# A change to a kernel

A Trainium2 kernel in Tile. Each change is traced through the code before it is run; then its result is given, and at the end why.

## The inputs

From the reference program:

~~~python
kernel_name = 'mk_conv_seq_d2_conv_nchw128_3ca195'
~~~

The reference program's inputs, by name, type and shape:

~~~text
x: float32 [32, 128, 56, 56]
L0_conv_dw_kernel: float32 [128, 1, 7, 7]
L0_conv_dw_bias: float32 [128]
L0_conv_ln_gamma: float32 [128]
L0_conv_ln_beta: float32 [128]
L0_conv_Wg: float32 [128, 8]
L0_conv_bg: float32 [8]
L0_conv_W1: float32 [8, 128, 512]
L0_conv_b1: float32 [8, 512]
L0_conv_W2: float32 [8, 512, 128]
L0_conv_b2: float32 [8, 128]
L0_conv_layer_scale: float32 [128, 1, 1]
L1_conv_w1: float32 [8, 128]
L1_conv_b1: float32 [8]
L1_conv_g1: float32 [8]
L1_conv_be1: float32 [8]
L1_conv_m1: float32 [8]
L1_conv_v1: float32 [8]
L1_conv_wh: float32 [128, 8]
L1_conv_bh: float32 [128]
L1_conv_ww: float32 [128, 8]
L1_conv_bw: float32 [128]
L1_conv_wc: float32 [128, 128, 3, 3]
L1_conv_bc: float32 [128]
L1_conv_g2: float32 [128]
L1_conv_be2: float32 [128]
L1_conv_m2: float32 [128]
L1_conv_v2: float32 [128]
~~~

## The kernel

This version passes the check below. Parts that the changes do not touch are left out, as marked.

~~~python
from contextlib import ExitStack
import concourse.bass as bass
import concourse.tile as tile
from concourse import mybir
from concourse.masks import make_identity
from concourse._compat import with_exitstack
F32 = mybir.dt.float32
I32 = mybir.dt.int32
U16 = mybir.dt.uint16
F16 = mybir.dt.float16
AF = mybir.ActivationFunctionType
ALU = mybir.AluOpType
AX = mybir.AxisListType
PSUM = bass.MemoryType.PSUM
DRAM = bass.MemoryType.DRAM
N, C, H, W = 32, 128, 56, 56
HW = H * W
T = N * HW
E = 8
CAP = int(1.25 * T / E)
FF = 4 * C
P = 128
NT = T // P
NPAIR = N // 2
TPP = 2 * HW // P
ST = -(-CAP // P)
BLK = 4
CHUNKS = (0, 4, 12, 20, 28, -(-ST // BLK))
NC_ = len(CHUNKS) - 1
CB = 8
RW = C + E + 1
KB = 8
VB = 2
WIN = 2 * H - 1
def bc(ap, shape):
    return ap.to_broadcast(shape)
@with_exitstack
def moe_conv_then_coordatt_kernel(ctx: ExitStack, tc: tile.TileContext, a: dict, out: bass.AP):
    nc = tc.nc
    def after(ins, other):
        tc.add_manual_dep(ins, other.name, mybir.DependencyInfo(mybir.DependencyClass.Sync, mybir.DependencyReason.DATA),
                          reason="the rows that all experts write")
    dram = ctx.enter_context(tc.tile_pool(name="dram", bufs=1, space=DRAM))
    y_d = dram.tile([N, C, HW], F32, name="y_d")
    xn_d = dram.tile([T + P, RW], F32, name="xn_d")
    acc_d = dram.tile([2 * T + E * ST * P, RW], F32, name="acc_d")
    const = ctx.enter_context(tc.tile_pool(name="const", bufs=1))
    def load(name, shape, src, eng=None):
        t = const.tile(list(shape), F32, name=name)
        (eng or nc.sync).dma_start(t, src)
        return t
    ident = const.tile([P, P], F32, name="ident")
    make_identity(nc, ident)
    zeros = const.tile([P, RW], F32, name="zeros")
    nc.gpsimd.memset(zeros, 0.0)
    none = const.tile([P, 1], F32, name="none")
    nc.gpsimd.memset(none, -1.0)
    nc.scalar.dma_start(xn_d[T : T + P, 0 : RW - 1], zeros[:, 0 : RW - 1])
    nc.scalar.dma_start(xn_d[T : T + P, RW - 1 : RW], none)
    gamma_c = load("gamma_c", [C, 1], a["ln_gamma"])
    beta_c = load("beta_c", [C, 1], a["ln_beta"])
    gamma_bc = load("gamma_bc", [P, C], a["ln_gamma"].rearrange("c x -> x c").partition_broadcast(P))
    wg = load("wg", [C, E], a["Wg"])
    bg_bc = load("bg_bc", [P, E], a["bg"].partition_broadcast(P))
    proj = const.tile([C, C + E], F32, name="proj")
    nc.vector.tensor_scalar(proj[:, 0:C], ident, -1.0 / C, None, ALU.add)
    logit_c = const.tile([P, E], F32, name="logit_c")
    with tc.tile_pool(name="setup", bufs=1) as sp, tc.tile_pool(name="setup_ps", bufs=1, space=PSUM) as spp:
        wgg = sp.tile([C, E], F32, name="wgg")
        nc.vector.tensor_scalar(wgg, wg, gamma_c, None, ALU.mult)
        pw = spp.tile([C, E], F32, name="pw")
        nc.tensor.matmul(pw, lhsT=proj[:, 0:C], rhs=wgg, start=True, stop=True)
        nc.vector.tensor_copy(proj[:, C : C + E], pw)
        beta_w = sp.tile([C, P], F32, name="beta_w")
        nc.vector.tensor_copy(beta_w, bc(beta_c, [C, P]))
        pb = spp.tile([P, E], F32, name="pb")
        nc.tensor.matmul(pb, lhsT=beta_w, rhs=wg, start=True, stop=True)
        nc.vector.tensor_tensor(logit_c, pb, bg_bc, ALU.add)
    with ExitStack() as st:
        cp1 = st.enter_context(tc.tile_pool(name="dwc", bufs=1))
        xp = st.enter_context(tc.tile_pool(name="dwx", bufs=3))
        wp = st.enter_context(tc.tile_pool(name="dww", bufs=3))
        yp = st.enter_context(tc.tile_pool(name="dwy", bufs=3))
        pp = st.enter_context(tc.tile_pool(name="dwp", bufs=8, space=PSUM))
        G = P // 2
        z49 = cp1.tile([P, TPP, RW], F32, name="z49")
        nc.gpsimd.memset(z49, 0.0)
        dwb = cp1.tile([P, C], F32, name="dwb")
        nc.sync.dma_start(dwb, a["dw_bias"].rearrange("c h -> (c h)").unsqueeze(0).partition_broadcast(P)
                          .rearrange("p x c -> p (x c)"))
        taps = a["dw_kernel"]
        NB = 4
        NI = N // NB
        bands = [cp1.tile([P, 7, G], F32, name=f"band_{k}") for k in range(3)]
        for t in bands:
            nc.gpsimd.memset(t, 0.0)
        for cp in range(C // 2):
            hk = wp.tile([P, 7, H], F32, tag="hk", name=f"hk{cp}")
            xt = xp.tile([P, N, W], F32, tag="xt", name=f"xt{cp}")
            band = bands[cp % 3]
            for c in range(2):
                rows = slice(c * G, c * G + H)
                src = bass.AP(taps.tensor, taps.offset + (2 * cp + c) * 7 * WIN, [[1, H], [WIN, 7], [1, H]])
                nc.sync.dma_start(hk[rows], src)
                nc.sync.dma_start(xt[rows], a["x"][:, 2 * cp + c].rearrange("n h w -> h n w"))
                nc.gpsimd.tensor_copy(band[rows, :, 0:H], hk[rows, :, ::-1])
            yt = yp.tile([P, 2, N // 2, W], F32, tag="yt", name=f"yt{cp}")
            for b in range(NB // 2):
                acc = [pp.tile([P, NI, W], F32, tag="acc", name=f"acc{cp}_{b}_{c}") for c in range(2)]
                for n, dw in enumerate((3, 0, 1, 2, 4, 5, 6)):
                    s = dw - 3
                    lo, hi = max(0, -s), W - max(0, s)
                    for half in range(2):
                        im = slice(half * N // 2 + b * NI, half * N // 2 + (b + 1) * NI)
                        for c in range(2):
                            rows = slice(c * G, c * G + H)
                            nc.tensor.matmul(
                                acc[c][half * G : (half + 1) * G, :, lo:hi],
                                lhsT=band[rows, dw, :],
                                rhs=xt[rows, im, lo + s : hi + s],
                                start=(n == 0),
                                stop=(n == 6),
                            )
                for c in range(2):
                    ch = c * (C // 2) + cp
                    dst = yt[:, c, b * NI : (b + 1) * NI, :]
                    if c == 0:
                        nc.scalar.activation(dst, acc[c], AF.Identity, bias=dwb[:, ch : ch + 1])
                    else:
                        nc.vector.tensor_scalar(dst, acc[c], dwb[:, ch : ch + 1], None, ALU.add)
            for half in range(2):
                for c in range(2):
                    nc.scalar.dma_start(
                        y_d[half * N // 2 : (half + 1) * N // 2, 2 * cp + c, :].rearrange("n (h w) -> h n w", h=H),
                        yt[half * G : half * G + H, c],
                    )
            if cp % 4 == 3:
                r0 = T + cp // 4 * TPP * P
                nc.scalar.dma_start(acc_d[r0 : r0 + TPP * P, :].rearrange("(p t) c -> p t c", p=P), z49)
    pr_stack = ExitStack()
    prp = pr_stack.enter_context(tc.tile_pool(name="prp", bufs=1))
    prio = prp.tile([P, E, NT], F32, name="prio")
    with ExitStack() as st:
        yp = st.enter_context(tc.tile_pool(name="lny", bufs=2))
        cp1 = st.enter_context(tc.tile_pool(name="lnc", bufs=3))
        xp = st.enter_context(tc.tile_pool(name="lnx", bufs=4))
        sp = st.enter_context(tc.tile_pool(name="lns", bufs=3))
        pp = st.enter_context(tc.tile_pool(name="lnp", bufs=8, space=PSUM))
        halves = ((0, TPP // 2), (TPP // 2, TPP))
        U = TPP - TPP // 2
        rank_e = sp.tile([P, E], F32, name="rank_e", bufs=1)
        for e in range(E):
            nc.gpsimd.memset(rank_e[:, e : e + 1], float(E - e))
        one_u = sp.tile([P, U], F32, name="one_u", bufs=1)
        nc.gpsimd.memset(one_u, 1.0)
        all_e = sp.tile([P, U], F32, name="all_e", bufs=1)
        nc.gpsimd.memset(all_e, float(E))
        yts = {}
        class Unit:
            def __init__(self, i, h):
                self.i, self.h = i, h
                self.j0, self.j1 = halves[h]
                self.n = self.j1 - self.j0
                self.nm = f"{i}_{h}"
            def tile(self, pool, tag, shape=None):
                t = pool.tile(shape or [P, U], F32, tag=tag, name=f"{tag}{self.nm}")
                return t[:, 0 : self.n]
            def over_tokens(self, x):
                return bc(x.unsqueeze(1), [P, self.n, E])
            def over_experts(self, x):
                return bc(x.unsqueeze(2), [P, self.n, E])
            def centre(self):
                if self.h == 0:
                    for i in range(len(yts), min(self.i + 2, NPAIR)):
                        yt = yp.tile([C, 2, HW], F32, tag="yt", name=f"lnyt{i}")
                        nc.sync.dma_start(yt, y_d[2 * i : 2 * i + 2].rearrange("n c f -> c n f"))
                        yts[i] = yt.rearrange("c n f -> c (n f)").rearrange("c (p j) -> c j p", j=TPP)
                yf = yts[self.i]
                self.cen = self.tile(cp1, "cen", [P, U, C + E])
                self.var = self.tile(sp, "var")
                if self.h == 1:
                    self.sq = cp1.tile([P, U, C], F32, tag="sqs", name=f"sqs{self.nm}", bufs=1)[:, 0 : self.n]
                for g in range(0, self.n, 3):
                    m = min(3, self.n - g)
                    ps = pp.tile([P, 3, C + E], F32, tag="ps", name=f"lnps{self.nm}_{g}")
                    for j in range(m):
                        nc.tensor.matmul(ps[:, j, :], lhsT=yf[:, self.j0 + g + j, :], rhs=proj, start=True, stop=True)
                    nc.scalar.copy(self.cen[:, g : g + m, :], ps[:, 0:m, :])
                    if self.h == 0:
                        for j in range(m):
                            sq = sp.tile([P, C], F32, tag="sq", name=f"sq{self.nm}_{g}_{j}")
# ... lines 192 to 194 left out
            def spread(self):
                self.rstd = self.tile(sp, "rstd")
                if self.h == 1:
                    nc.vector.tensor_reduce(self.var, self.sq, AX.X, ALU.add)
                nc.gpsimd.tensor_scalar(self.var, self.var, 1.0 / C, 1e-6, ALU.mult, ALU.add)
                nc.gpsimd.tensor_tensor(self.rstd, self.var, bc(mhalf, [P, self.n]), ALU.pow)
            def normalise(self):
                n = self.n
                self.row = self.tile(xp, "xn", [P, U, RW])
                xn = self.row[:, :, 0:C]
                rstd = self.rstd
                for j in range(n):
                    nc.vector.scalar_tensor_tensor(xn[:, j, :], self.cen[:, j, 0:C], rstd[:, j : j + 1], gamma_bc,
                                                   ALU.mult, ALU.mult)
                l = self.tile(sp, "lgs", [P, U, E])
                nc.vector.tensor_tensor(l, self.cen[:, :, C : C + E], self.over_experts(rstd), ALU.mult)
                nc.vector.tensor_tensor(l, l, self.over_tokens(logit_c), ALU.add)
                t = self.tile(sp, "gt", [P, U, E])
                self.oh = [self.tile(sp, f"oh{k}", [P, U, E]) for k in range(2)]
                self.m = [self.tile(sp, f"m{k}") for k in range(2)]
                self.first, second = self.tile(sp, "first"), self.tile(sp, "second")
                for k in range(2):
                    nc.vector.tensor_reduce(self.m[k], l, AX.X, ALU.max)
                    nc.vector.tensor_tensor(t, l, self.over_experts(self.m[k]), ALU.is_equal)
                    nc.vector.tensor_tensor(t, t, self.over_tokens(rank_e), ALU.mult)
                    mx = (self.first, second)[k]
                    nc.vector.tensor_reduce(mx, t, AX.X, ALU.max)
                    nc.vector.tensor_tensor(self.oh[k], self.over_tokens(rank_e), self.over_experts(mx), ALU.is_equal)
                    if k == 0:
                        nc.vector.scalar_tensor_tensor(l, self.oh[0], -3.0e38, l, ALU.mult, ALU.add)
                nc.vector.tensor_tensor(self.m[1], self.m[1], self.m[0], ALU.subtract)
            def exp(self):
                nc.scalar.activation(self.m[1], self.m[1], AF.Exp)
            def gates(self):
                n, mx, w0, w1 = self.n, self.m[1], self.tile(sp, "w0"), self.tile(sp, "w1")
                one = one_u[:, 0:n]
                t = self.tile(sp, "gt2", [P, U, E])
                nc.vector.tensor_tensor(mx, mx, one, ALU.min)
                nc.vector.tensor_tensor(w0, mx, one, ALU.add)
                nc.vector.reciprocal(w0, w0)
                nc.vector.scalar_tensor_tensor(w0, w0, 0.5, one, ALU.max, ALU.min)
                nc.vector.tensor_tensor(w1, mx, w0, ALU.mult)
                row, oh = self.row, self.oh
                nc.vector.tensor_tensor(row[:, :, C : C + E], oh[0], self.over_experts(w0), ALU.mult)
                nc.vector.tensor_tensor(t, oh[1], self.over_experts(w1), ALU.mult)
                nc.vector.tensor_tensor(row[:, :, C : C + E], row[:, :, C : C + E], t, ALU.add)
                nc.vector.scalar_tensor_tensor(row[:, :, C + E : RW], self.first.unsqueeze(2), -1.0,
                                               all_e[:, 0:n].unsqueeze(2), ALU.mult, ALU.add)
                nc.vector.tensor_tensor(oh[1], oh[0], oh[1], ALU.add)
                cols = slice(self.i * TPP + self.j0, self.i * TPP + self.j1)
                nc.vector.tensor_tensor(prio[:, :, cols].rearrange("p e t -> p t e"), oh[1], self.over_experts(w0), ALU.mult)
                rows = slice(self.i * TPP * P, (self.i + 1) * TPP * P)
                for d in (xn_d, acc_d):
                    nc.sync.dma_start(d[rows, :].rearrange("(p j) c -> p j c", p=P)[:, self.j0 : self.j1, :], row)
        mhalf = sp.tile([P, 1], F32, name="mhalf", bufs=1)
        nc.gpsimd.memset(mhalf, -0.5)
        units = [Unit(i, h) for i in range(NPAIR) for h in range(2)]
        for k in range(len(units) + 2):
            if k < len(units):
                units[k].centre()
            if k >= 2:
                units[k - 2].exp()
            if 1 <= k <= len(units):
                units[k - 1].normalise()
            if k < len(units):
                units[k].spread()
            if k >= 2:
                units[k - 2].gates()
    with ExitStack() as st:
        rc = st.enter_context(tc.tile_pool(name="rc", bufs=1))
        sp = st.enter_context(tc.tile_pool(name="rts", bufs=2))
        rpp = st.enter_context(tc.tile_pool(name="rtp", bufs=1, space=PSUM))
        ones = rc.tile([P, P], F32, name="ones")
        nc.gpsimd.memset(ones, 1.0)
        ones_h = rc.tile([P, P], F16, name="ones_h")
        nc.gpsimd.memset(ones_h, 1.0)
        ones_t = rc.tile([P, NT], F16, name="ones_t")
        nc.gpsimd.memset(ones_t, 1.0)
        before = rc.tile([P, P], F32, name="before")
        nc.gpsimd.affine_select(out=before, in_=ones, compare_op=ALU.is_gt, fill=0.0,
                                base=0, pattern=[[1, P]], channel_multiplier=-1)
        before_h = rc.tile([P, P], F16, name="before_h")
        nc.vector.tensor_copy(before_h, before)
        behind_h = rc.tile([P, P], F16, name="behind_h")
        nc.gpsimd.affine_select(out=before, in_=ones, compare_op=ALU.is_gt, fill=0.0,
                                base=0, pattern=[[-1, P]], channel_multiplier=1)
        nc.vector.tensor_copy(behind_h, before)
        ii = rc.tile([P, ST], I32, name="ii")
        iota_h = rc.tile([P, ST], F32, name="iota_h")
        nc.gpsimd.iota(ii, pattern=[[1, ST]], base=0, channel_multiplier=0)
        nc.vector.tensor_copy(iota_h, ii)
        kk = rc.tile([P, KB], I32, name="kk")
        iota_k = rc.tile([P, KB], F32, name="iota_k")
        nc.gpsimd.iota(kk, pattern=[[1, KB]], base=0, channel_multiplier=0)
        nc.vector.tensor_copy(iota_k, kk)
        pk = rc.tile([P, KB], F32, name="pk")
        nc.gpsimd.iota(kk, pattern=[[P, KB]], base=0, channel_multiplier=1)
        nc.vector.tensor_copy(pk, kk)
        pcol = pk[:, 0:1]
        spare = rc.tile([P, ST], F32, name="spare")
        nc.vector.tensor_scalar(spare, iota_h, float(P), float(T), ALU.mult, ALU.add)
        nc.vector.tensor_scalar(spare, spare, pcol, None, ALU.add)
        to_come = rc.tile([1, NC_], F32, name="to_come")
        for c in range(NC_):
            nc.gpsimd.memset(to_come[:, c : c + 1], float(BLK * P * (1 - CHUNKS[c]) - 1))
        most = rc.tile([1, NC_], F32, name="most")
        for c in range(NC_):
            nc.gpsimd.memset(most[:, c : c + 1], float(BLK * P * (CHUNKS[c + 1] - CHUNKS[c] + 1) - 1))
        first = rc.tile([P, 1], F32, name="first")
        nc.vector.tensor_copy(first, spare[:, 0:1])
        shift = rc.tile([P, 1], F32, name="shift")
        nc.vector.tensor_scalar(shift, pcol, -float(P), None, ALU.add)
        junk = rc.tile([P, NT], F32, name="junk")
        class Routing:
            def __init__(self, n):
                t = lambda name, shape, dt: rc.tile(list(shape), dt, name=f"{name}_r{n}")
                self.cnt = t("cnt", [P, 1], F32)
                self.mid = t("mid", [P, 1], F32)
                self.enough = t("enough", [P, 1], F32)
                self.thr = t("thr", [P, 1], F32)
                self.room = t("room", [P, 1], F32)
                self.eq = t("eq", [P, NT], F16)
                self.run = t("run", [P, NT], F16)
                self.nth = t("nth", [P, NT], F32)
                self.keep = t("keep", [P, NT], F16)
                self.gone = t("gone", [P, NT], F16)
                self.n = t("n", [P, 1], F16)
                self.bi = t("bi", [P, 1], I32)
                self.lo = t("lo", [P, 1], I32)
                self.left = t("left", [1, NC_], F32)
                self.room_l = t("room_l", [P, 1], F32)
                self.h0 = t("h0", [P, 1], F32)
                self.v = t("v", [P, KB * P], U16)
                self.bit = t("bit", [P, P + NT], U16)
                self.dist = t("dist", [P, KB * P], F16)
                self.full = t("full", [P, KB * P], F16)
                self.hk = t("hk", [P, KB], F32)
                self.hot = t("hot", [P, 2, KB, ST], F16)
                self.q = t("q", [P, ST], F32)
                self.qi = t("qi", [P, ST], I32)
                self.a = t("a", [P, ST], F32)
                self.pair = t("pair", [P, ST], F32)
                self.beyond = t("beyond", [P, ST], F32)
                self.ps = rpp.tile([P, 2, ST], F32, name=f"ps_r{n}")
            def steps(self, e, idx):
                r, out = self, []
                tot = r.ps[:, 0, 0:1]
                def step(f):
                    out.append(f)
                def count(op, scalar):
                    nc.vector.tensor_scalar(junk, prio[:, e, :], scalar, None, op, ALU.add, accum_out=r.cnt)
                    nc.tensor.matmul(tot, lhsT=ones, rhs=r.cnt, start=True, stop=True)
                for b in range(1, 25):
                    @step
                    def _(b=b):
                        if b == 1:
                            nc.vector.memset(r.thr, 0.5)
                        else:
                            nc.vector.tensor_scalar(r.enough, tot, float(CAP), 2.0 ** (1 - b), ALU.is_ge, ALU.mult)
                            nc.vector.tensor_tensor(r.thr, r.thr, r.enough, ALU.add)
                        nc.vector.tensor_scalar(r.mid, r.thr, 2.0**-b, None, ALU.add)
                        count(ALU.is_ge, r.mid)
                @step
                def _():
                    nc.vector.tensor_scalar(r.enough, tot, float(CAP), 2.0**-24, ALU.is_ge, ALU.mult)
                    nc.vector.tensor_tensor(r.thr, r.thr, r.enough, ALU.add)
                    count(ALU.is_gt, r.thr)
                by_pair = r.run.rearrange("p (i j) -> p i j", j=TPP)
                @step
                def _():
                    nc.vector.tensor_scalar(r.room, tot, -1.0, float(CAP) + 0.5, ALU.mult, ALU.add)
                    nc.vector.tensor_scalar(r.eq, prio[:, e, :], r.thr, None, ALU.is_equal)
                    nc.vector.tensor_tensor_scan(r.run, ones_t, r.eq, 0.0, ALU.mult, ALU.add)
                    pre = r.ps[:, 0, 0:NPAIR]
                    nc.tensor.matmul(pre, lhsT=before_h, rhs=by_pair[:, :, TPP - 1], start=True, stop=False)
                    nc.tensor.matmul(pre[:, 1:NPAIR], lhsT=behind_h, rhs=by_pair[:, 0 : NPAIR - 1, TPP - 1],
                                     start=False, stop=True)
                @step
                def _():
                    nc.vector.tensor_tensor(r.nth.rearrange("p (i j) -> p i j", j=TPP), by_pair,
                                            bc(r.ps[:, 0, 0:NPAIR].unsqueeze(2), [P, NPAIR, TPP]), ALU.add)
                @step
                def _():
                    nc.vector.scalar_tensor_tensor(r.keep, r.nth, r.room, r.eq, ALU.is_le, ALU.mult)
                @step
                def _():
                    nc.vector.scalar_tensor_tensor(r.keep, prio[:, e, :], r.thr, r.keep, ALU.is_gt, ALU.add)
                @step
                def _():
                    nc.vector.tensor_tensor_scan(r.gone, ones_t, r.keep, 0.0, ALU.add, ALU.subtract)
                    nc.vector.tensor_scalar(r.n, r.gone[:, NT - 1 : NT], -1.0, float(NT), ALU.mult, ALU.add)
                    nc.tensor.matmul(r.ps[:, 0, 0:1], lhsT=before_h, rhs=r.n, start=True, stop=True)
                    nc.tensor.matmul(r.ps[:, 0, 1:2], lhsT=ones_h, rhs=r.n, start=True, stop=True)
                @step
                def _():
                    base = r.ps[:, 0, 0:2]
                    nc.vector.tensor_copy(r.bi, base[:, 0:1])
                    nc.vector.tensor_copy(idx[2], base[0:1, 1:2])
                    nc.vector.tensor_scalar(r.left, to_come, base[0:1, 1:2], 0.0, ALU.add, ALU.max)
                    nc.vector.tensor_tensor(idx[3], r.left, most, ALU.min)
                    nc.vector.tensor_scalar(idx[3], idx[3], (BLK * P).bit_length() - 1, None, ALU.logical_shift_right)
                    nc.vector.tensor_scalar(r.lo, r.bi, P - 1, None, ALU.bitwise_and)
                    nc.vector.tensor_scalar(r.bi, r.bi, 7, None, ALU.logical_shift_right)
                    nc.vector.tensor_scalar(r.room_l, r.lo, -1.0, float(P), ALU.mult, ALU.add)
                    nc.vector.tensor_copy(r.h0, r.bi)
                @step
                def _():
                    nc.vector.memset(r.v[:, P + NT : KB * P], 0)
                    nc.vector.scalar_tensor_tensor(r.v[:, P : P + NT], r.gone, r.room_l, r.keep, ALU.add, ALU.mult)
                W_ = P + NT
                for b in range(10):
                    @step
                    def _(b=b):
                        s, v, bit = 1 << b, r.v, r.bit
                        if b == 0:
                            nc.vector.memset(v[:, 0:P], 0)
                        nc.vector.tensor_scalar(bit, v[:, 0:W_], b, 1, ALU.logical_shift_right, ALU.bitwise_and)
                        nc.vector.tensor_tensor(bit, bit, v[:, 0:W_], ALU.mult)
                        nc.vector.tensor_tensor(v[:, 0:W_], v[:, 0:W_], bit, ALU.subtract)
                        nc.vector.tensor_tensor(v[:, 0 : W_ - s], v[:, 0 : W_ - s], bit[:, s:W_], ALU.add)
                @step
                def _():
                    nc.vector.tensor_copy(r.dist, r.v)
                    nc.vector.tensor_scalar(r.full, r.v, 0, None, ALU.is_gt)
                    nc.vector.tensor_scalar(r.hk, iota_k, r.h0, None, ALU.add)
                @step
                def _():
                    nc.vector.tensor_tensor(r.hot[:, 0], bc(iota_h.unsqueeze(1), [P, KB, ST]),
                                            bc(r.hk.unsqueeze(2), [P, KB, ST]), ALU.is_equal)
                @step
                def _():
                    nc.vector.tensor_tensor(r.hot[:, 1], r.hot[:, 0], bc(pk.unsqueeze(2), [P, KB, ST]), ALU.mult)
                @step
                def _():
                    for g, src in enumerate((r.dist, r.full)):
                        for k in range(KB):
                            nc.tensor.matmul(r.ps[:, g, :], lhsT=src[:, k * P : (k + 1) * P], rhs=r.hot[:, g, k, :],
                                             start=(k == 0), stop=(k == KB - 1))
                @step
                def _():
                    nc.vector.tensor_copy(r.q, r.ps[:, 1, :])
                    nc.vector.tensor_copy(r.qi, r.ps[:, 1, :])
                    nc.vector.tensor_scalar(r.qi, r.qi, P - 1, None, ALU.bitwise_and)
                    nc.vector.tensor_tensor(r.q, r.ps[:, 0, :], r.q, ALU.add)
                @step
                def _():
                    q, pair = r.q, r.pair
                    nc.vector.tensor_copy(r.a, r.qi)
                    nc.vector.tensor_tensor(q, q, r.a, ALU.subtract)
                    nc.vector.tensor_scalar(q, q, shift, None, ALU.add)
                    nc.vector.tensor_scalar(pair, q, -float(TPP // 2), 1.0 / TPP, ALU.add, ALU.mult)
                    nc.vector.tensor_scalar(pair, pair, float(3 << 22), -float(3 << 22), ALU.add, ALU.add)
                    nc.vector.scalar_tensor_tensor(q, pair, float(TPP * (P - 1)), q, ALU.mult, ALU.add)
                @step
                def _():
                    a = r.a
                    nc.vector.scalar_tensor_tensor(a, a, float(TPP), r.q, ALU.mult, ALU.add)
                    nc.vector.tensor_tensor(a, a, spare, ALU.subtract)
                    nc.vector.scalar_tensor_tensor(a, r.ps[:, 0, :], 0.0, a, ALU.is_gt, ALU.mult)
                    nc.vector.tensor_tensor(a, a, spare, ALU.add)
                @step
                def _():
                    nc.vector.tensor_scalar(idx[0], r.a, first, None, ALU.min)
                    nc.vector.tensor_scalar(r.beyond, r.a, float(T), float(e * ST * P), ALU.is_ge, ALU.mult)
                    nc.vector.scalar_tensor_tensor(idx[1], r.a, float(T), r.beyond, ALU.add, ALU.add)
                return out
        FO = 16
        cp1 = st.enter_context(tc.tile_pool(name="fc", bufs=1))
        wp = st.enter_context(tc.tile_pool(name="fw", bufs=2))
        xp = st.enter_context(tc.tile_pool(name="fx", bufs=20))
        tp = st.enter_context(tc.tile_pool(name="ft", bufs=2))
        hp = st.enter_context(tc.tile_pool(name="fh", bufs=2))
        op = st.enter_context(tc.tile_pool(name="fo", bufs=FO))
        xsp = st.enter_context(tc.tile_pool(name="fs", bufs=2))
        ptp = st.enter_context(tc.tile_pool(name="fpt", bufs=1, space=PSUM))
        php = st.enter_context(tc.tile_pool(name="fph", bufs=3, space=PSUM))
        pyp = st.enter_context(tc.tile_pool(name="fpy", bufs=2, space=PSUM))
        NF = FF // P
        ls_bc = cp1.tile([P, C], F32, name="ls_bc")
        nc.sync.dma_start(ls_bc, a["layer_scale"].partition_broadcast(P))
        b1 = cp1.tile([P, E, NF], F32, name="b1")
        nc.sync.dma_start(b1, a["b1"])
        b2 = cp1.tile([P, E, C], F32, name="b2")
        nc.sync.dma_start(b2, a["b2"].rearrange("e c -> (e c)").unsqueeze(0).partition_broadcast(P)
                          .rearrange("p x (e c) -> p (x e) c", e=E))
        nc.vector.tensor_tensor(b2, b2, bc(ls_bc.unsqueeze(1), [P, E, C]), ALU.mult)
        tiles = [(t, min(P, CAP - t * P)) for t in range(ST)]
        blocks = [tiles[i : i + BLK] for i in range(0, ST, BLK)]
        def gather(e, i, idx, xg):
            for k, (t, n) in enumerate(blocks[i]):
                nc.gpsimd.indirect_dma_start(
                    out=xg[0:n, k, :], out_offset=None, in_=xn_d[:, :],
                    in_offset=bass.IndirectOffsetOnAxis(ap=idx[0][0:n, t : t + 1], axis=0),
                )
        def turn(e, i, xg):
            N_ = sum(n for _, n in blocks[i])
            pt = ptp.tile([C, BLK * P], F32, tag="pt", name=f"pt{e}_{i}")
            for k, (t, n) in enumerate(blocks[i]):
                nc.tensor.transpose(pt[:, k * P : k * P + n], xg[0:n, k, 0:C], ident[0:n, 0:n])
            xt = tp.tile([C, BLK * P], F32, tag="xt", name=f"fxt{e}_{i}")
            nc.vector.tensor_copy(xt[:, 0:N_], pt[:, 0:N_])
            return xt
        def front(e, i, w, xt):
            N_ = sum(n for _, n in blocks[i])
            ht = hp.tile([P, NF, BLK * P], F32, tag="ht", name=f"ht{e}_{i}")
            for f in range(NF):
                ph = php.tile([P, BLK * P], F32, tag="ph", name=f"ph{e}_{i}_{f}")
                nc.tensor.matmul(ph[:, 0:N_], lhsT=w[0][:, f * P : (f + 1) * P], rhs=xt[:, 0:N_], start=True, stop=True)
                nc.scalar.activation(ht[:, f, 0:N_], ph[:, 0:N_], AF.Gelu, bias=w[2][:, f : f + 1])
            return ht
        def back(e, i, w2, ht, xg, idx):
            py = pyp.tile([P, BLK, C], F32, tag="py", name=f"py{e}_{i}")
            for k, (t, n) in enumerate(blocks[i]):
                for f in range(NF):
                    nc.tensor.matmul(py[0:n, k, :], lhsT=ht[:, f, k * P : k * P + n], rhs=w2[:, f, :],
                                     start=(f == 0), stop=(f == NF - 1))
            nb, t0 = len(blocks[i]), blocks[i][0][0]
            own = sp.tile([P, BLK], F32, tag="own", name=f"own{e}_{i}")
            row = sp.tile([P, BLK], I32, tag="row", bufs=FO, name=f"row{e}_{i}")
            yo = op.tile([P, BLK, RW], F32, tag="yo", name=f"yo{e}_{i}")
            ys = xsp.tile([P, BLK, C], F32, tag="ys", name=f"ys{e}_{i}")
            whole = [x for x in blocks[i] if x[1] == P]
            parts = [(0, len(whole), P)] if whole else []
            parts += [(k, k + 1, n) for k, (t, n) in enumerate(blocks[i]) if n < P]
            for k0, k1, n in parts:
                nc.vector.tensor_scalar(own[0:n, k0:k1], xg[0:n, k0:k1, RW - 1], float(e), None, ALU.is_equal)
                nc.vector.scalar_tensor_tensor(row[0:n, k0:k1], own[0:n, k0:k1], -float(T), idx[1][0:n, t0 + k0 : t0 + k1],
                                               ALU.mult, ALU.add)
                for k in range(k0, k1):
                    nc.scalar.activation(yo[0:n, k, :], xg[0:n, k, :], AF.Copy, scale=own[0:n, k : k + 1])
                shape = [n, k1 - k0, C]
                y, x = ys[0:n, k0:k1, :], yo[0:n, k0:k1, 0:C]
                nc.vector.tensor_tensor(y, py[0:n, k0:k1, :], bc(b2[0:n, e : e + 1, :], shape), ALU.add)
                nc.vector.tensor_tensor(y, y, bc(xg[0:n, k0:k1, C + e : C + e + 1], shape), ALU.mult)
                nc.vector.tensor_tensor(x, x, y, ALU.add)
            return yo, row
        def scatter(e, i, yo, row):
            for k, (t, n) in enumerate(blocks[i]):
                d = nc.gpsimd.indirect_dma_start(
                    out=acc_d[:, :], out_offset=bass.IndirectOffsetOnAxis(ap=row[0:n, k : k + 1], axis=0),
                    in_=yo[0:n, k, :], in_offset=None,
                )
                tc.declare_no_dep(d.ins, group="acc", reason="a token's first and second expert have a row each")
                tc.add_to_no_dep_group("acc", d.ins)
        def new_idx(e):
            return [rc.tile([P, ST], I32, name=f"idx0_{e}"), rc.tile([P, ST], F32, name=f"idx1_{e}"),
                    rc.tile([1, 1], I32, name=f"taken_{e}"), rc.tile([1, NC_], I32, name=f"parts_{e}")]
        def load_weights(e):
            w1 = wp.tile([C, FF], F32, tag="w1", name=f"w1_{e}")
            nc.sync.dma_start(w1, a["W1"][e])
            w2 = wp.tile([P, NF, C], F32, tag="w2", name=f"w2_{e}")
            nc.sync.dma_start(w2, a["W2"][e].rearrange("(f p) c -> p f c", p=P))
            return w1, w2
        def weights(e, w1, w2):
            nc.gpsimd.tensor_tensor(w2, w2, bc(ls_bc.unsqueeze(1), [P, NF, C]), ALU.mult)
            pb = php.tile([P, BLK * P], F32, tag="ph", name=f"pb_{e}")[:, 0:NF]
            for f in range(NF):
                nc.tensor.matmul(pb[:, f : f + 1], lhsT=w1[:, f * P : (f + 1) * P], rhs=beta_c, start=True, stop=True)
            bias = wp.tile([P, NF], F32, tag="bias", name=f"bias_{e}")
            nc.vector.tensor_tensor(bias, pb, b1[:, e, :], ALU.add)
            return w1, w2, bias
        chunks = [range(CHUNKS[c], CHUNKS[c + 1]) for c in range(NC_)]
        xgs, yos = {}, {}
        def compute(e, c, w, steps):
            todo = chunks[c]
            xts, hts, at = {}, {}, 0
            for s in range(todo.start, todo.stop + 2):
# ... lines 562 to 565 left out
                if s - 2 in todo:
                    yos[e, s - 2] = back(e, s - 2, w[1], hts.pop(s - 2), xgs.pop((e, s - 2)), idxs[e])
                upto = len(steps) * (s + 1 - todo.start) // (len(todo) + 2)
                for f in steps[at:upto]:
                    f()
                at = upto
        def taken_blocks(e, c, parts, do, others=None):
            n = len(chunks[c])
            for k in tc.Switch({mybir.EngineType.Pool: parts[c]}, n + 1):
                for s in chunks[c][:k]:
                    do(s)
                if others and (k or not c):
                    for s in chunks[c][k:]:
                        others(s)
        def rows_for(e, c):
            for s in chunks[c]:
                xgs[e, s] = xp.tile([P, BLK, RW], F32, tag="xg", name=f"xg{e}_{s}")
        def gathers(e, c, parts):
            taken_blocks(e, c, parts, lambda s: gather(e, s, idxs[e], xgs[e, s]),
                         lambda s: nc.gpsimd.memset(xgs[e, s], 0.0))
        def scatters(e, c, parts):
            taken_blocks(e, c, parts, lambda s: scatter(e, s, *yos[e, s]))
# ... lines 588 to 599 left out
        def some_routing(n):
            nonlocal issued
            n = min(n, len(order) - issued)
            issued += n
            return order[issued - n : issued]
        def counted(e):
            assert issued >= ready[e]
            _, parts = nc.values_load_multi_w_load_instructions(
                idxs[e][3], engines=[mybir.EngineType.Pool], min_val=0, max_val=CB,
                skip_runtime_bounds_check_because="it is limited to the blocks of the largest chunk")
            return parts
        PIECES = (16, 32, 32, 24, 16), (16, 32, 28, 16, 8)
# ... lines 612 to 653 left out
        for k in range(FO):
            yo = op.tile([P, BLK, RW], F32, tag="yo", name=f"yo_end{k}")
            fence.append(nc.vector.memset(yo[:, :, 0:1], 0.0).ins)
    pr_stack.close()
    with ExitStack() as st:
        cp1 = st.enter_context(tc.tile_pool(name="cc", bufs=1))
        xp = st.enter_context(tc.tile_pool(name="cx", bufs=2))
        kp = st.enter_context(tc.tile_pool(name="ck", bufs=4))
        sp = st.enter_context(tc.tile_pool(name="cs", bufs=2))
        op = st.enter_context(tc.tile_pool(name="co", bufs=3))
        vp = st.enter_context(tc.tile_pool(name="cv", bufs=VB))
        ptp = st.enter_context(tc.tile_pool(name="cpt", bufs=2, space=PSUM))
        psp = st.enter_context(tc.tile_pool(name="cps", bufs=1, space=PSUM))
        pcp = st.enter_context(tc.tile_pool(name="cpc", bufs=5, space=PSUM))
        MIP = 8
        def vec(name, n):
            t = cp1.tile([n, 1], F32, name=f"v_{name}")
            nc.sync.dma_start(t, a[name])
            return t
        wc = cp1.tile([C, 3, 3, C], F32, name="wc")
        nc.sync.dma_start(wc.rearrange("c h w o -> c (h w) o"), a["wc"])
        wk = [wc[:, 0], cp1.tile([C, 3, C], F32, name="wk1"), cp1.tile([C, 3, C], F32, name="wk2"), wc[:, 2]]
# ... lines 676 to 678 left out
        for t in wk[1:3]:
            nc.vector.tensor_scalar(t, t, 0.5, None, ALU.mult)
        w1t = cp1.tile([C, MIP], F32, name="w1t")
        nc.sync.dma_start(w1t, a["w1"])
        wht = cp1.tile([MIP, C], F32, name="wht")
        nc.sync.dma_start(wht, a["wh"])
        wwt = cp1.tile([MIP, C], F32, name="wwt")
        nc.sync.dma_start(wwt, a["ww"])
        for t in (wht, wwt):
            nc.vector.tensor_scalar(t, t, 1.0 / 6.0, None, ALU.mult)
        bh, bw = vec("bh", C), vec("bw", C)
        def folded(g, be, mean, v, b, n):
            vg, vb, vm, vv, vbias = (vec(x, n) for x in (g, be, mean, v, b))
            s = cp1.tile([n, 1], F32, name=f"s_{g}")
            o = cp1.tile([n, 1], F32, name=f"o_{g}")
            mh = cp1.tile([n, 1], F32, name=f"mh_{g}")
            nc.gpsimd.memset(mh, -0.5)
            nc.vector.tensor_scalar(s, vv, 1e-5, None, ALU.add)
            nc.gpsimd.tensor_tensor(s, s, mh, ALU.pow)
            nc.vector.tensor_tensor(s, s, vg, ALU.mult)
            nc.vector.tensor_tensor(o, vbias, vm, ALU.subtract)
            nc.vector.tensor_tensor(o, o, s, ALU.mult)
            nc.vector.tensor_tensor(o, o, vb, ALU.add)
            return s, o
        s1, o1 = folded("g1", "be1", "m1", "v1", "b1m", MIP)
        s2, o2 = folded("g2", "be2", "m2", "v2", "bc", C)
        pads = []
        for k in range(2):
            t = cp1.tile([C, H + 2, W + 2], F32, name=f"pad{k}")
            nc.gpsimd.memset(t, 0.0)
            pads.append(t)
        QT = 7
        L = H + W
        def load_pair(i):
            x1 = xp.tile([C, 2, HW], F32, tag="x1", name=f"x1_{i}")
            nc.sync.dma_start(x1, a["x"][2 * i : 2 * i + 2].rearrange("n c h w -> c n (h w)"))
            return x1
        def combine(i, q, x1):
            j0 = i * TPP + q * QT
            xn = kp.tile([P, QT, C], F32, tag="cxn", name=f"cxn{i}_{q}")
            x2 = kp.tile([P, QT, C], F32, tag="cx2", name=f"cx2{i}_{q}")
            for t, r0 in ((xn, j0 * P), (x2, T + j0 * P)):
                d = nc.sync.dma_start(t, acc_d[r0 : r0 + QT * P, 0:C].rearrange("(j p) c -> p j c", p=P))
                for x in fence:
                    after(d.ins, x)
            nc.gpsimd.tensor_tensor(xn, xn, x2, ALU.add)
            xf = x1.rearrange("c n f -> c (n f)")
            for g in range(0, QT, 4):
                n = min(4, QT - g)
                pt = ptp.tile([C, 4 * P], F32, tag="pt", name=f"cpt{i}_{q}_{g}")
                for j in range(n):
                    nc.tensor.transpose(pt[:, j * P : (j + 1) * P], xn[:, g + j, :], ident)
                cols = slice((q * QT + g) * P, (q * QT + g + n) * P)
                nc.vector.scalar_tensor_tensor(xf[:, cols], pt[:, 0 : n * P], beta_c, xf[:, cols], ALU.add, ALU.add)
        def attend(i, im, x1):
            img = x1[:, im, :].rearrange("c (h w) -> c h w", h=H)
            nm = f"{i}_{im}"
            qs = sp.tile([C, L, 4], F32, tag="qs", name=f"qs{nm}")
            nc.vector.tensor_reduce(qs[:, 0:H, :], img.rearrange("c h (q v) -> c h q v", q=4), AX.X, ALU.add)
            nc.vector.tensor_reduce(qs[:, H:L, :], img.rearrange("c (q v) w -> c w q v", q=4), AX.X, ALU.add)
            ab = sp.tile([C, L], F32, tag="ab", name=f"ab{nm}")
            sm = sp.tile([C, L], F32, tag="sm", name=f"sm{nm}")
            nc.vector.tensor_tensor(ab, qs[:, :, 0], qs[:, :, 1], ALU.add)
            nc.vector.tensor_tensor(sm, qs[:, :, 2], qs[:, :, 3], ALU.add)
            nc.vector.tensor_tensor(sm, sm, ab, ALU.add)
            nc.vector.tensor_scalar(sm, sm, 1.0 / 56, None, ALU.mult)
            nc.vector.scalar_tensor_tensor(sm, ab, 1.0 / 28, sm, ALU.mult, ALU.add)
            nc.vector.scalar_tensor_tensor(sm, qs[:, :, 0], 1.0 / 14, sm, ALU.mult, ALU.add)
            pa = psp.tile([C, 2, L], F32, tag="pa", name=f"cpa{nm}")
            py = pa[0:MIP, 0, :]
            nc.tensor.matmul(py, lhsT=w1t, rhs=sm, start=True, stop=True)
            z = sp.tile([MIP, L], F32, tag="z", name=f"z{nm}")
            r = sp.tile([MIP, L], F32, tag="r", name=f"r{nm}")
            nc.vector.tensor_scalar(z, py, s1, o1, ALU.mult, ALU.add)
            nc.vector.tensor_scalar(r, z, 3.0, 0.0, ALU.add, ALU.max)
            nc.vector.scalar_tensor_tensor(z, r, 6.0, z, ALU.min, ALU.mult)
            ah = sp.tile([C, H], F32, tag="ah", name=f"ah{nm}")
            aw = sp.tile([C, W], F32, tag="aw", name=f"aw{nm}")
# ... lines 757 to 765 left out
            v = vp.tile([C, 4, H // 2, W + 2], F32, tag="v", name=f"v{nm}")
# ... lines 767 to 770 left out
        RP = 7
        def conv(i, im, ch, v):
# ... lines 773 to 775 left out
            for k in (1, 2, 0, 3):
                m[k] = pcp.tile([C, RP, W], F32, tag="pc", name=f"pc{nm}_{k}")
# ... lines 778 to 780 left out
            y = op.tile([C, RP, 2, W], F32, tag="y", name=f"y{nm}")
            m1 = op.tile([C, RP, W], F32, tag="m1", name=f"m1{nm}")
# ... lines 783 to 787 left out
            ot = op.tile([C, 2 * RP, W], F32, tag="ot", name=f"ot{nm}")
            nc.scalar.activation(ot, y.rearrange("c r t w -> c (r t) w"), AF.Silu, bias=o2, scale=s2)
            nc.scalar.dma_start(out[2 * i + im][:, 2 * ch * RP : 2 * (ch + 1) * RP, :], ot)
        NCH = H // 2 // RP
        NQ = TPP // QT
# ... lines 793 to 842 left out
def kernel(**inputs):
# ... lines 844 to 850 left out
    for name, v in _layout(_np, {k: _np.asarray(x) for k, x in inputs.items()}).items():
        v = _np.ascontiguousarray(v)
        arrays[f"in_{name}"] = v
        args[name] = nc.dram_tensor(f"in_{name}", v.shape, _mybir.dt.from_np(v.dtype), kind="ExternalInput").ap()
    out = nc.dram_tensor("out_0", (N, C, H, W), F32, kind="ExternalOutput").ap()
# ... lines 856 to 860 left out
~~~

## The check

Each version is built for the chip and then run in the instruction-level simulator with its race detector on. The run must end, and the outputs must be finite and agree with the reference within bounds. A version can fail by a data race, a semaphore race, a deadlock, NaN or inf, wrong values, a read of memory that it has not written, or a refusal by the build. The simulator fills memory that was never written with NaN and refuses most reads of bytes that still belong to an earlier tile. Tile gives a tile its slot at its first write; tiles of one tag take their slots in the order in which the code first writes them, while other ready work may be reordered; a deadlock over slots is found when the kernel is built.

## Change 1, to the kernel above

~~~diff
--- before.py
+++ after.py
@@ -29,6 +29,10 @@
 NC_ = len(CHUNKS) - 1
 CB = 8
 RW = C + E + 1
+T1 = T + P
+ZF = 16
+ZA = 8
+ZT = 7
 KB = 8
 VB = 2
 WIN = 2 * H - 1
@@ -42,8 +46,7 @@
                           reason="the rows that all experts write")
     dram = ctx.enter_context(tc.tile_pool(name="dram", bufs=1, space=DRAM))
     y_d = dram.tile([N, C, HW], F32, name="y_d")
-    xn_d = dram.tile([T + P, RW], F32, name="xn_d")
-    acc_d = dram.tile([2 * T + E * ST * P, RW], F32, name="acc_d")
+    acc_d = dram.tile([T1 + T + E * ST * P, RW], F32, name="acc_d")
     const = ctx.enter_context(tc.tile_pool(name="const", bufs=1))
     def load(name, shape, src, eng=None):
         t = const.tile(list(shape), F32, name=name)
@@ -55,8 +58,16 @@
     nc.gpsimd.memset(zeros, 0.0)
     none = const.tile([P, 1], F32, name="none")
     nc.gpsimd.memset(none, -1.0)
-    nc.scalar.dma_start(xn_d[T : T + P, 0 : RW - 1], zeros[:, 0 : RW - 1])
-    nc.scalar.dma_start(xn_d[T : T + P, RW - 1 : RW], none)
+    nc.scalar.dma_start(acc_d[T:T1, 0 : RW - 1], zeros[:, 0 : RW - 1])
+    nc.scalar.dma_start(acc_d[T:T1, RW - 1 : RW], none)
+    def zero_part(k, eng, z):
+        rows = acc_d[T1 + k * T // ZF : T1 + (k + 1) * T // ZF, :]
+        eng.dma_start(rows.rearrange("(p s t) c -> p s t c", p=P, t=ZT),
+                      bc(z.unsqueeze(1), [P, T // ZF // P // ZT, ZT, RW]))
+    def zero_rows(pool):
+        z = pool.tile([P, ZT, RW], F32, name="zero_rows", bufs=1)
+        nc.gpsimd.memset(z, 0.0)
+        return z
     gamma_c = load("gamma_c", [C, 1], a["ln_gamma"])
     beta_c = load("beta_c", [C, 1], a["ln_beta"])
     gamma_bc = load("gamma_bc", [P, C], a["ln_gamma"].rearrange("c x -> x c").partition_broadcast(P))
@@ -83,8 +94,7 @@
         yp = st.enter_context(tc.tile_pool(name="dwy", bufs=3))
         pp = st.enter_context(tc.tile_pool(name="dwp", bufs=8, space=PSUM))
         G = P // 2
-        z49 = cp1.tile([P, TPP, RW], F32, name="z49")
-        nc.gpsimd.memset(z49, 0.0)
+        zr = zero_rows(cp1)
         dwb = cp1.tile([P, C], F32, name="dwb")
         nc.sync.dma_start(dwb, a["dw_bias"].rearrange("c h -> (c h)").unsqueeze(0).partition_broadcast(P)
                           .rearrange("p x c -> p (x c)"))
@@ -134,9 +144,8 @@
                         y_d[half * N // 2 : (half + 1) * N // 2, 2 * cp + c, :].rearrange("n (h w) -> h n w", h=H),
                         yt[half * G : half * G + H, c],
                     )
-            if cp % 4 == 3:
-                r0 = T + cp // 4 * TPP * P
-                nc.scalar.dma_start(acc_d[r0 : r0 + TPP * P, :].rearrange("(p t) c -> p t c", p=P), z49)
+            if cp % (C // 2 // ZA) == C // 2 // ZA - 1:
+                zero_part(cp // (C // 2 // ZA), nc.scalar, zr)
     pr_stack = ExitStack()
     prp = pr_stack.enter_context(tc.tile_pool(name="prp", bufs=1))
     prio = prp.tile([P, E, NT], F32, name="prio")
@@ -155,6 +164,7 @@
         nc.gpsimd.memset(one_u, 1.0)
         all_e = sp.tile([P, U], F32, name="all_e", bufs=1)
         nc.gpsimd.memset(all_e, float(E))
+        zr2 = zero_rows(cp1)
         yts = {}
         class Unit:
             def __init__(self, i, h):
@@ -212,17 +222,18 @@
                 t = self.tile(sp, "gt", [P, U, E])
                 self.oh = [self.tile(sp, f"oh{k}", [P, U, E]) for k in range(2)]
                 self.m = [self.tile(sp, f"m{k}") for k in range(2)]
-                self.first, second = self.tile(sp, "first"), self.tile(sp, "second")
+                self.later, second = self.tile(sp, "later"), self.tile(sp, "second")
                 for k in range(2):
                     nc.vector.tensor_reduce(self.m[k], l, AX.X, ALU.max)
                     nc.vector.tensor_tensor(t, l, self.over_experts(self.m[k]), ALU.is_equal)
                     nc.vector.tensor_tensor(t, t, self.over_tokens(rank_e), ALU.mult)
-                    mx = (self.first, second)[k]
+                    mx = (self.later, second)[k]
                     nc.vector.tensor_reduce(mx, t, AX.X, ALU.max)
                     nc.vector.tensor_tensor(self.oh[k], self.over_tokens(rank_e), self.over_experts(mx), ALU.is_equal)
                     if k == 0:
                         nc.vector.scalar_tensor_tensor(l, self.oh[0], -3.0e38, l, ALU.mult, ALU.add)
                 nc.vector.tensor_tensor(self.m[1], self.m[1], self.m[0], ALU.subtract)
+                nc.vector.tensor_tensor(self.later, self.later, second, ALU.min)
             def exp(self):
                 nc.scalar.activation(self.m[1], self.m[1], AF.Exp)
             def gates(self):
@@ -238,14 +249,13 @@
                 nc.vector.tensor_tensor(row[:, :, C : C + E], oh[0], self.over_experts(w0), ALU.mult)
                 nc.vector.tensor_tensor(t, oh[1], self.over_experts(w1), ALU.mult)
                 nc.vector.tensor_tensor(row[:, :, C : C + E], row[:, :, C : C + E], t, ALU.add)
-                nc.vector.scalar_tensor_tensor(row[:, :, C + E : RW], self.first.unsqueeze(2), -1.0,
+                nc.vector.scalar_tensor_tensor(row[:, :, C + E : RW], self.later.unsqueeze(2), -1.0,
                                                all_e[:, 0:n].unsqueeze(2), ALU.mult, ALU.add)
                 nc.vector.tensor_tensor(oh[1], oh[0], oh[1], ALU.add)
                 cols = slice(self.i * TPP + self.j0, self.i * TPP + self.j1)
                 nc.vector.tensor_tensor(prio[:, :, cols].rearrange("p e t -> p t e"), oh[1], self.over_experts(w0), ALU.mult)
                 rows = slice(self.i * TPP * P, (self.i + 1) * TPP * P)
-                for d in (xn_d, acc_d):
-                    nc.sync.dma_start(d[rows, :].rearrange("(p j) c -> p j c", p=P)[:, self.j0 : self.j1, :], row)
+                nc.sync.dma_start(acc_d[rows, :].rearrange("(p j) c -> p j c", p=P)[:, self.j0 : self.j1, :], row)
         mhalf = sp.tile([P, 1], F32, name="mhalf", bufs=1)
         nc.gpsimd.memset(mhalf, -0.5)
         units = [Unit(i, h) for i in range(NPAIR) for h in range(2)]
@@ -260,6 +270,8 @@
                 units[k].spread()
             if k >= 2:
                 units[k - 2].gates()
+            for z in range(k * (ZF - ZA) // len(units), min(k + 1, len(units)) * (ZF - ZA) // len(units)):
+                zero_part(ZA + z, nc.sync, zr2)
     with ExitStack() as st:
         rc = st.enter_context(tc.tile_pool(name="rc", bufs=1))
         sp = st.enter_context(tc.tile_pool(name="rts", bufs=2))
@@ -456,7 +468,7 @@
                 def _():
                     nc.vector.tensor_scalar(idx[0], r.a, first, None, ALU.min)
                     nc.vector.tensor_scalar(r.beyond, r.a, float(T), float(e * ST * P), ALU.is_ge, ALU.mult)
-                    nc.vector.scalar_tensor_tensor(idx[1], r.a, float(T), r.beyond, ALU.add, ALU.add)
+                    nc.vector.scalar_tensor_tensor(idx[1], r.a, float(T1), r.beyond, ALU.add, ALU.add)
                 return out
         FO = 16
         cp1 = st.enter_context(tc.tile_pool(name="fc", bufs=1))
@@ -482,10 +494,12 @@
         blocks = [tiles[i : i + BLK] for i in range(0, ST, BLK)]
         def gather(e, i, idx, xg):
             for k, (t, n) in enumerate(blocks[i]):
-                nc.gpsimd.indirect_dma_start(
-                    out=xg[0:n, k, :], out_offset=None, in_=xn_d[:, :],
+                d = nc.gpsimd.indirect_dma_start(
+                    out=xg[0:n, k, :], out_offset=None, in_=acc_d[0:T1, :],
                     in_offset=bass.IndirectOffsetOnAxis(ap=idx[0][0:n, t : t + 1], axis=0),
                 )
+                tc.declare_no_dep(d.ins, group="acc", reason="nobody gathers a token behind the later one of its experts")
+                tc.add_to_no_dep_group("acc", d.ins)
         def turn(e, i, xg):
             N_ = sum(n for _, n in blocks[i])
             pt = ptp.tile([C, BLK * P], F32, tag="pt", name=f"pt{e}_{i}")
@@ -518,7 +532,7 @@
             parts += [(k, k + 1, n) for k, (t, n) in enumerate(blocks[i]) if n < P]
             for k0, k1, n in parts:
                 nc.vector.tensor_scalar(own[0:n, k0:k1], xg[0:n, k0:k1, RW - 1], float(e), None, ALU.is_equal)
-                nc.vector.scalar_tensor_tensor(row[0:n, k0:k1], own[0:n, k0:k1], -float(T), idx[1][0:n, t0 + k0 : t0 + k1],
+                nc.vector.scalar_tensor_tensor(row[0:n, k0:k1], own[0:n, k0:k1], -float(T1), idx[1][0:n, t0 + k0 : t0 + k1],
                                                ALU.mult, ALU.add)
                 for k in range(k0, k1):
                     nc.scalar.activation(yo[0:n, k, :], xg[0:n, k, :], AF.Copy, scale=own[0:n, k : k + 1])
@@ -534,7 +548,7 @@
                     out=acc_d[:, :], out_offset=bass.IndirectOffsetOnAxis(ap=row[0:n, k : k + 1], axis=0),
                     in_=yo[0:n, k, :], in_offset=None,
                 )
-                tc.declare_no_dep(d.ins, group="acc", reason="a token's first and second expert have a row each")
+                tc.declare_no_dep(d.ins, group="acc", reason="the experts of a token have a row each")
                 tc.add_to_no_dep_group("acc", d.ins)
         def new_idx(e):
             return [rc.tile([P, ST], I32, name=f"idx0_{e}"), rc.tile([P, ST], F32, name=f"idx1_{e}"),
@@ -717,7 +731,7 @@
             j0 = i * TPP + q * QT
             xn = kp.tile([P, QT, C], F32, tag="cxn", name=f"cxn{i}_{q}")
             x2 = kp.tile([P, QT, C], F32, tag="cx2", name=f"cx2{i}_{q}")
-            for t, r0 in ((xn, j0 * P), (x2, T + j0 * P)):
+            for t, r0 in ((xn, j0 * P), (x2, T1 + j0 * P)):
                 d = nc.sync.dma_start(t, acc_d[r0 : r0 + QT * P, 0:C].rearrange("(j p) c -> p j c", p=P))
                 for x in fence:
                     after(d.ins, x)
~~~

### Trace

1. The diff hunk by hunk.
- Constants: T1 = T + P, ZF = 16, ZA = 8, ZT = 7.
- DRAM: `xn_d` disappears. `acc_d` becomes [T1 + T + E*ST*P, RW].
- Spare rows (zeros, and -1 in the last column) move to `acc_d[T:T1]`. New helpers `zero_part` and `zero_rows` appear.
- Conv phase: `z49` (49 rows per partition) becomes `zr` (7 rows). Zeroing is issued on every 8th `cp`, on scalar.
- LN phase: adds `zr2` in pool `lnc`, and tags `first` -> `later`. A new in-place `ALU.min` is added, column RW-1 comes from `later`, the row is written once to `acc_d`, and zero parts go on sync.
- Routing: `idx[1]` is offset by T1.
- Gather reads `acc_d[0:T1]` and joins group "acc".
- `back` subtracts T1. Only the reason text of the scatter changes. `combine` reads its second half at T1.

2. Zero fill arithmetic. T = 32*3136 = 100352. T/ZF = 6272 = 128*49, so the middle dimension is 6272//128//7 = 7 and `(p s t)` is 128*7*7, which is exact. The source `z.unsqueeze(1)` goes from [P,1,7,137] to [P,7,7,137] with a step of 0. A repeating source is allowed by the Trainium skill's DMA page; only destinations must name each element once. Row bounds: k=0 gives T1..T1+6272, and k=15 ends at T1+T.

3. Do the loops emit all 16 parts? In the conv phase C//2//ZA = 8, so cp = 7, 15, ..., 63 gives k = 0..7. In the LN phase len(units) = 32 and the factor is 8. At k=0 range(0,0) is empty; k=3 gives range(0,1), part 8; k=15 gives range(3,4), part 11; k=31 gives range(7,8), part 15; k=32 and 33 give range(8,8), empty. Every row T1..T1+T is written once before the scatters.

4. LN space, in bytes per partition.
- const: 512+576+32+32+32+512+32+32+544+32 = 2336. prio: 25088. lny: 2*25088 = 50176.
- lnc: cen 3*13600 = 40800, sqs 12800, new zero tile 3840.
- lnx: 4*13728 = 54912.
- lns: five [25,8] tags 3*800 each = 12000; eight [25] tags 3*128 each = 3072; sq 1536; singles 320.
- Sum 206880, against about 208 KiB. That leaves about 6,000. Lines 192 to 194 are left out, but they were present before. The conv phase shrinks by about 23 KB.

5. Does `later` name the right expert? `rank_e[:, e]` is E - e, so the smaller rank is the larger expert number. `nc.vector.tensor_tensor(self.later, self.later, second, ALU.min)` follows both reductions and both `oh` comparisons, so no earlier reader sees the changed value. Example: experts 5 and 2 have ranks 3 and 6, the min is 3, and `-1*3 + 8` = 5. `gates` runs one unit later. The tag has 3 buffers, as `first` had, with at most two units live between `normalise` and `gates`. No printed line still reads `self.first`.

6. Row indices. A valid slot has a = token < T, so idx[0] = token, and idx[1] = token + T1 since `beyond` is 0. With own = 1 the row is token; with own = 0 it is T1 + token. An empty slot has a = T + 128t + p, and idx[0] = min(a, T+p) lands in rows T..T1-1, which hold -1, so own = 0 for every expert. Its scatter row is T1 + T + e*ST*P + 128t + p. With ST = 123 the maximum is T1+T+7*15744+15743, the last row of `acc_d`. All values are near 326784, exact in fp32.

7. Values. The later expert writes `xg*1 + y` to the token's row, and the earlier one writes `y` to T1+token. If the later expert drops the token for capacity, the LN row stays there and already is the residual. If the earlier one drops it, the zero fill stays. `combine` adds rows j0*P and T1+j0*P, columns 0:C. The sum is the same as before for all four cases.

8. Can a gather see a row already overwritten? Only expert `later` writes rows below T. Token with experts 2 and 5: expert 2's gather must finish before expert 5's scatter. The group removes the direct edge. Pool issue order alone does not prove it for this pair, since the Trainium skill's DMA page says nothing orders DMAs across the 16 engines, and a row may ride a different one in the gather and in the scatter. The data chain does order them: `nc.tensor.transpose(... xg[0:n, k, 0:C] ...)` for expert 2 waits for its gather's completion. Expert 5's transposes and matmuls come later on TensorE, whose matmuls run in program order; then `tensor_tensor(y, py...)`, `x + y` into `yo`, and the scatter waits on `yo`. This chain carries real semaphores.

9. Does a prefetched gather of e+1 clash with running scatters of e? Scatters of e write token rows only for tokens whose later expert is e, and such a token is never routed to e+1: prio is 0 there, while the threshold starts at 0.5. Other scatters land at T1 and beyond, outside the gather's rows. Spare rows T..T1-1 are never scattered to. The loop over experts is in the left-out lines 612 to 653; ascending order is assumed, matching `e * ST * P` and the names. Within one expert, gather and scatter of the same row are joined through `xg` and `yo`.

10. Does the first gather still wait for the LN rows and the spare rows? Those plain DMAs are not in group "acc", so the overlap with `acc_d[0:T1]` keeps their dependencies. Later gathers are issued from the Pool queue after that wait. Scatters likewise keep theirs on the zero parts.

11. Final reads. `combine` still waits on `fence`, 16 memsets on slots of `yo`, each of which needs the scatter of its slot complete. The gathers on `acc_d` are reads and need nothing from `combine`.

12. Skipped blocks. `xg` is memset to 0, so for e = 0 own = 1 and the row is idx1 - T1, but `scatters` uses the same `parts` and leaves these blocks out. Nothing lands in a token row.

13. Weighing. No certain fault was found. The riskiest new access is the gather from `acc_d[0:T1]` without an edge to the scatters. It is closed by `ALU.min` on the ranks together with the chain through the transposes. The remaining doubts are the unseen expert order and whether a detector takes indirect footprints as whole ranges; the earlier group of scatters over `acc_d[:, :]` speaks against the latter. The forecast is a pass.

Verdict before the run: it passes the check (chance of passing: 82 in 100).

### Result

The version passed the check.

## Why change 1 passed

A near version was refused by the build:

~~~text
ValueError: Not enough space for pool "fs" with 4 kb per partition, max_allocated=0 in MemoryType.SB. There was 3.0625 kb per partition left
  Pool allocated at kernel.py:474
  line 865, in kernel: moe_conv_then_coordatt_kernel(tc, args, out)
~~~

From that version to this one (the hunks that bear on the fault; one other is left out):

~~~diff
--- before.py
+++ after.py
@@ -55,14 +55,18 @@
     ident = const.tile([P, P], F32, name="ident")
     make_identity(nc, ident)
-    zeros = const.tile([P, ZT, RW], F32, name="zeros")
+    zeros = const.tile([P, RW], F32, name="zeros")
     nc.gpsimd.memset(zeros, 0.0)
     none = const.tile([P, 1], F32, name="none")
     nc.gpsimd.memset(none, -1.0)
-    nc.scalar.dma_start(acc_d[T:T1, 0 : RW - 1], zeros[:, 0, 0 : RW - 1])
+    nc.scalar.dma_start(acc_d[T:T1, 0 : RW - 1], zeros[:, 0 : RW - 1])
     nc.scalar.dma_start(acc_d[T:T1, RW - 1 : RW], none)
-    def zero_part(k, eng):
+    def zero_part(k, eng, z):
         rows = acc_d[T1 + k * T // ZF : T1 + (k + 1) * T // ZF, :]
         eng.dma_start(rows.rearrange("(p s t) c -> p s t c", p=P, t=ZT),
-                      bc(zeros.unsqueeze(1), [P, T // ZF // P // ZT, ZT, RW]))
+                      bc(z.unsqueeze(1), [P, T // ZF // P // ZT, ZT, RW]))
+    def zero_rows(pool):
+        z = pool.tile([P, ZT, RW], F32, name="zero_rows", bufs=1)
+        nc.gpsimd.memset(z, 0.0)
+        return z
     gamma_c = load("gamma_c", [C, 1], a["ln_gamma"])
     beta_c = load("beta_c", [C, 1], a["ln_beta"])
@@ -91,4 +95,5 @@
         pp = st.enter_context(tc.tile_pool(name="dwp", bufs=8, space=PSUM))
         G = P // 2
+        zr = zero_rows(cp1)
         dwb = cp1.tile([P, C], F32, name="dwb")
         nc.sync.dma_start(dwb, a["dw_bias"].rearrange("c h -> (c h)").unsqueeze(0).partition_broadcast(P)
@@ -141,5 +146,5 @@
                     )
             if cp % (C // 2 // ZA) == C // 2 // ZA - 1:
-                zero_part(cp // (C // 2 // ZA), nc.scalar)
+                zero_part(cp // (C // 2 // ZA), nc.scalar, zr)
     pr_stack = ExitStack()
     prp = pr_stack.enter_context(tc.tile_pool(name="prp", bufs=1))
@@ -160,4 +165,5 @@
         all_e = sp.tile([P, U], F32, name="all_e", bufs=1)
         nc.gpsimd.memset(all_e, float(E))
+        zr2 = zero_rows(cp1)
         yts = {}
         class Unit:
@@ -266,5 +272,5 @@
                 units[k - 2].gates()
             for z in range(k * (ZF - ZA) // len(units), min(k + 1, len(units)) * (ZF - ZA) // len(units)):
-                zero_part(ZA + z, nc.sync)
+                zero_part(ZA + z, nc.sync, zr2)
     with ExitStack() as st:
         rc = st.enter_context(tc.tile_pool(name="rc", bufs=1))
~~~

Two places could have broken.

Space: the near version kept the seven-row zero tile in `const`, which stays open for the whole kernel. [P, ZT, RW] is 7*137*4 = 3836 bytes, padded to 3840; [P, RW] is 548, padded to 576. Pool "fs" in the expert phase holds two [P, BLK, C] tiles, 4096 bytes. The message gives 3.0625 kb left, 3136 bytes, so 960 were missing. Here `zeros = const.tile([P, RW], ...)` returns 3264 bytes, so 6400 are free before "fs" and 2304 after. The seven-row tiles come from `zero_rows(cp1)` in "dwc" and "lnc", whose ExitStacks close before the expert pools open. The deciding rule, that all open pools must fit together, comes from the message.

Order: gathers and scatters now share `acc_d` without edges. `nc.vector.tensor_tensor(self.later, self.later, second, ALU.min)` gives the token row to the higher-numbered expert. If experts run in ascending order (left out), the lower one has gathered already: its transpose waits for the gather. Tag "pt" has one buffer, first written in code order, so the later expert's transposes, and then its scatter, follow. The near run stopped at the build and tests none of this; the pass of this version supports it in the simulator only.

On a chip. No chip run of this version is shown, and a pass in the simulator leaves that open.

The trace in hindsight. The forecast was right. Steps 5, 8 and 9 decided it, through the minimum rank and the transpose chain. Steps 8 and 9 assumed ascending experts; that loop is left out. Step 4's sum, 206880, recounts exactly, but covers only the LN phase; the expert phase, where the near version failed, was never considered.

Step 6, "All values are near 326784", is false: they run from 0 to 326783, still exact in fp32. Step 12, "`xg` is memset to 0", is too wide: `if others and (k or not c)` issues no memset when k is 0 and c is above 0; its conclusion about scatters stands.

The pass settles, for this checker, the doubt about whole-range footprints of indirect accesses.

To carry over. When a scratch tile grows, find the pool that holds it and add up the tightest phase during which that pool is open, not only the phase that uses the tile. When a gather joins a no-dependency group with scatters on one tensor, find the data chain that orders each shared row.
